# A change to a kernel

A Trainium2 kernel in raw Bass. Each change is traced through the code before it is run; then its result is given, and at the end why.

## The inputs

From the reference program:

~~~python
kernel_name = 'mk_seq_postln_d2_jaxref_r8_1ad02a'
~~~

The reference program's inputs, by name, type and shape:

~~~text
L0_attn_x: float32 [4, 512, 256]
L0_attn_Wq: float32 [256, 256]
L0_attn_Wk: float32 [256, 256]
L0_attn_Wv: float32 [256, 256]
L0_attn_Wo: float32 [256, 256]
L0_attn_Wb: float32 [256, 16]
L0_ffn_amp_w: float32 [256, 256]
L0_ffn_amp_b: float32 [256]
L0_ffn_ph_w: float32 [256, 256]
L0_ffn_ph_b: float32 [256]
L0_ffn_ent_w: float32 [2, 256, 1024]
L0_ffn_ent_b: float32 [2, 1024]
L0_ffn_ent_pw: float32 [2, 1024, 256]
L0_ffn_ent_pb: float32 [2, 256]
L0_ffn_path_w: float32 [2, 2, 256, 256]
L0_ffn_path_b: float32 [2, 2, 256]
L0_ffn_phase: float32 [2, 2, 256]
L0_ffn_ln3_g: float32 [2, 256]
L0_ffn_ln3_b: float32 [2, 256]
L0_ffn_ln4_g: float32 [2, 256]
L0_ffn_ln4_b: float32 [2, 256]
L1_attn_c_attn_w: float32 [288, 256]
L1_attn_c_attn_b: float32 [288]
L1_attn_c_proj_w: float32 [256, 256]
L1_attn_c_proj_b: float32 [256]
L1_ffn_Wg: float32 [256, 8]
L1_ffn_W: float32 [8, 256, 256]
L1_ffn_b: float32 [8, 256]
~~~

## The kernel

This version passes the check below. Parts that the changes do not touch are left out, as marked.

~~~python
from contextlib import ExitStack
import numpy as np
import concourse.bass as bass
from concourse import mybir
ALU = mybir.AluOpType
ACT = mybir.ActivationFunctionType
AX = mybir.AxisListType
F32 = mybir.dt.float32
BF16 = mybir.dt.bfloat16
P = 128
B, N, D, H = 4, 512, 256, 16
HD = D // H
KD = D // P
R = 32
NT = N // R
G4 = 4
NG = NT // G4
HG = H // 4
CH = 16
# ... lines 20 to 30 left out
    def sem(name):
        held.append(nc.alloc_semaphore(prefix + name))
        return held[-1]
    return sem
def bcast(ap, dims):
    return bass.AP(tensor=ap.tensor, offset=ap.offset, ap=[list(ap.ap[0])] + [list(d) for d in dims])
def rows_bcast(dram, offset, n):
    return bass.AP(tensor=dram.tensor, offset=dram.offset + offset, ap=[[0, P], [1, n]])
def phase_qkv(nc, g):
    with ExitStack() as ctx:
        sb = lambda n, s, d=F32: ctx.enter_context(nc.sbuf_tensor(n, s, d))
        sem = semaphores(nc, ctx, "")
# ... lines 43 to 61 left out
        ps = g.ps
# ... lines 63 to 82 left out
        def _(act):
            for j, wd in enumerate((g.Wq, g.Wk, g.Wv)):
                act.dma_start(w[:, :, j * D:(j + 1) * D], wd.rearrange("(k p) n -> p k n", p=P)).then_inc(ld_w, 16)
# ... lines 86 to 104 left out
            for q in range(NG + 1):
# ... lines 106 to 109 left out
                if q < NG:
                    act.wait_ge(v_sb, (q + 1) * G4)
                    gs = slice(q * G4, (q + 1) * G4)
                    nc.scalar.activation(g.beta[:, gs, :], g.beta[:, gs, :], ACT.Exp, scale=-1.0).then_inc(bexp, 1)
# ... lines 114 to 119 left out
                if q < NG:
                    act.wait_ge(ss_ok, q + 1)
                    act.wait_ge(pad_ok, 5)
                    nc.scalar.activation(ss[:, :, :], ss[:, :, :], ACT.Sqrt, bias=g.eps[:, 1:2]).then_inc(rs_ok, 1)
        @block.vector
        def _(dve):
            nc.vector.memset(g.eps[:, 0:1], EPS_LN).then_inc(pad_ok, 1)
            nc.vector.memset(g.eps[:, 1:2], EPS_L2).then_inc(pad_ok, 1)
# ... lines 128 to 130 left out
            def evac(c):
                dve.wait_ge(v_ps, c + 1)
                nc.vector.tensor_copy(g.VK[:, c, :, 0:HD], ps[:, 4 + c % 2, 0:D].rearrange("p (h e) -> p h e", h=H))
                nc.vector.tensor_copy(g.beta[:, c, :], ps[:, 4 + c % 2, D:D + H]).then_inc(v_sb, 1)
            def group(q):
                gs = slice(q * G4, (q + 1) * G4)
                rs = slice(q % 2 * G4, q % 2 * G4 + G4)
                be = g.beta[:, gs, :]
                dve.wait_ge(bexp, q + 1)
                nc.vector.tensor_scalar(be, be, 0.5, 0.5, ALU.mult, ALU.add).then_inc(beta_ok, 1)
# ... lines 141 to 148 left out
                nc.vector.tensor_tensor(t1v, qv, cv, ALU.mult).then_inc(cos_ok, 1)
                dve.wait_ge(beta_ok, 2 * q + 1)
                nc.vector.reciprocal(be, be).then_inc(beta_ok, 1)
# ... lines 152 to 154 left out
                nc.vector.tensor_reduce(ss[:, :, :], t2[:, :, D:].rearrange("p c (h e) -> p c h e", e=HD), AX.X, ALU.add).then_inc(ss_ok, 1)
                dve.wait_ge(sin_ok, 4 * (q + 1))
                dve.wait_ge(cos_ok, q + 1)
                nc.vector.tensor_tensor(qk[:, rs, D:], t1[:, :, D:], t2[:, :, D:], ALU.add).then_inc(rot_ok, 1)
                dve.wait_ge(rs_ok, 2 * q + 1)
                nc.vector.reciprocal(ss[:, :, :], ss[:, :, :]).then_inc(rs_ok, 1)
# ... lines 161 to 163 left out
                nc.vector.tensor_tensor(qp[:, :, :, HD:2 * HD], t1v[:, :, 0:H, :], t2[:, :, 0:D].rearrange("p c (h e) -> p c h e", e=HD), ALU.add).then_inc(rot_ok, 1)
# ... lines 165 to 180 left out
        def _(pool):
            def group(q):
                gs = slice(q * G4, (q + 1) * G4)
                rs = slice(q % 2 * G4, q % 2 * G4 + G4)
# ... lines 185 to 189 left out
                nc.gpsimd.tensor_tensor(t2[:, :, D:], qk[:, rs, D:], qk[:, rs, D:], ALU.mult).then_inc(sq_ok, 1)
                for h in (0, H):
                    if h:
                        pool.wait_ge(ss_ok, q + 1)
                    for lo, hi in ((0, 8), (8, 0)):
                        sv = bcast(sinT[:, gs, lo:lo + 8], [[HD, G4], [0, H], [1, 8]])
                        nc.gpsimd.tensor_tensor(t2v[:, :, h:h + H, lo:lo + 8], qv[:, :, h:h + H, hi:hi + 8], sv, ALU.mult).then_inc(sin_ok, 1)
# ... lines 197 to 202 left out
                nc.gpsimd.tensor_tensor(kn[:, :, :, 0:HD], kv, bcast(ss[:, :, :], [[H, G4], [1, H], [0, HD]]), ALU.mult).then_inc(kn_ok, 1)
                pool.wait_ge(kn_ok, q + 1)
                pool.wait_ge(beta_ok, 2 * q + 2)
                nc.gpsimd.tensor_tensor(g.KBP[:, gs, :, HD:2 * HD], kn[:, :, :, 0:HD], bcast(g.beta[:, gs, :], [[H, G4], [1, H], [0, HD]]), ALU.mult).then_inc(kb_ok, 1)
# ... lines 207 to 260 left out
def phase_delta(nc, g):
    ps = g.ps
    UW = g.KT
    NV, NB2 = 3, 2 * NT
    with ExitStack() as both:
        sb = lambda n, s, d=F32: both.enter_context(nc.sbuf_tensor(n, s, d))
        VA = sb("v_new", [P, NV, H, 2 * HD])
        IS = sb("eye_and_state", [P, 2, B, 2, 2, HD])
# ... lines 269 to 271 left out
def delta_blocks(nc, g, ps, UW, VA, IS, eye, minus, half):
    with ExitStack() as ctx:
        sb = lambda n, s, d=F32: ctx.enter_context(nc.sbuf_tensor(n, s, d))
        sem = semaphores(nc, ctx, "")
# ... lines 276 to 278 left out
        tmp = sb("update", [P, 64 * CH])
# ... lines 280 to 290 left out
        def diagonal(copy, c, b):
            r = slice(R * b, R * b + R)
            src = ps[r, 4 * (c % 2):4 * (c % 2) + 4, :].rearrange("p j (q m) -> p j q m", q=HG)[:, :, :, R * b:R * b + R].rearrange("p j q (f m) -> p j q f m", f=2)
# ... lines 294 to 296 left out
        def load_blocks(eng, q, hf):
            eng.wait_ge(gram_st[q], 16)
            for b in range(B):
                p0 = 2 * NT * b + 8 * q + hf
                src = bass.AP(tensor=g.gram_d.tensor, offset=((R * b + CH * hf) * NT + 4 * q) * 2 * CH * H + hf * CH * H,
                              ap=[[2 * CH * H, 4], [NT * 2 * CH * H, CH], [1, CH * H]])
                eng.dma_start(L[p0:p0 + 7:2, :, :, :].rearrange("p j h i -> p j (h i)"), src).then_inc(l_ok, 16)
        def load_inverse(eng, n, hf):
# ... lines 305 to 309 left out
            for b in range(B):
                r0, p0 = R * b + CH * hf, 2 * NT * b + 4 * n + hf
                src = bass.AP(tensor=g.inv_d.tensor, offset=p0 * CH * CH * H, ap=[[CH * H, CH], [2 * CH * CH * H, 2], [1, CH * H]])
                eng.dma_start(TD[n % ND][r0:r0 + CH, :, 2 * b + hf, :, :].rearrange("p c h i -> p c (h i)"), src).then_inc(td_ld[n % ND], 16)
# ... lines 314 to 338 left out
        def _(dve):
# ... lines 340 to 344 left out
            for j in range(CH - 1):
# ... lines 346 to 354 left out
                nc.vector.tensor_tensor(t, a, tj, ALU.mult).then_inc(t_step, 1)
                dve.wait_ge(t_step, 2 * j + 1)
                nc.vector.tensor_tensor(ti, ti, t, ALU.subtract).then_inc(t_step, 1)
# ... lines 358 to 377 left out
        def _(pool):
# ... lines 379 to 386 left out
            for f in range(2):
                for q in range(2):
                    nc.gpsimd.tensor_copy(IS[:, f, :, :, q, :], bcast(eye[:, :], [[0, B], [HD, 2], [1, HD]])).then_inc(start_ok, 1)
            pool.wait_ge(bh_ok, 1)
            pool.wait_ge(l_ok, 16 * 2 * B * NQ)
            for j0, j1 in zip(LA, LA[1:] + [CH]):
                lj = L[:, j0:j1, :, :].rearrange("p j h i -> p (j h) i")
                nc.gpsimd.tensor_tensor(lj, lj, bcast(bh[:, j0:j1, :], [[1, (j1 - j0) * H], [0, CH]]), ALU.mult).then_inc(la_ok, 1)
# ... lines 395 to 398 left out
        def _(sp):
            sp.wait_ge(g.beta_st, 16)
            for b in range(B):
                for hf in range(2):
                    src = bass.AP(tensor=g.beta_d.tensor, offset=(R * b + CH * hf) * NT * H, ap=[[H, NT], [NT * H, CH], [1, H]])
                    p0 = 2 * NT * b + hf
                    sp.dma_start(bl[p0:p0 + 2 * NT - 1:2, :, :], src).then_inc(bl_ok, 16)
# ... lines 406 to 418 left out
def delta_scan(nc, g, ps, UW, VA, IS, minus, half, NV, NB2):
    with ExitStack() as ctx:
        sem = semaphores(nc, ctx, "")
# ... lines 422 to 453 left out
        def _(dve):
            for s in range(1, NB2):
                for f in range(2):
# ... lines 457 to 459 left out
                    for j in range(2):
                        st = IS[:, f, :, j, :, :].rearrange("p b q e -> p b (q e)")
                        nc.vector.scalar_tensor_tensor(out=st, in0=ps[:, 4 * f:4 * f + 4, 2 * HD * j:2 * HD * (j + 1)], scalar=minus[:, j:j + 1], in1=st,
                                                       op0=ALU.mult, op1=ALU.add).then_inc(is_ok[f], 1)
        @block.scalar
        def _(act):
            for s in range(NB2):
                for f in range(2):
# ... lines 468 to 470 left out
                    nc.scalar.activation(VA[:, s % NV, 8 * f:8 * f + 8, 0:HD].rearrange("p (q x j) e -> p q x j e", q=2, x=2),
                                         ps[:, 4 * f:4 * f + 2, VO:2 * VO].rearrange("p x (q j e) -> p q x j e", q=2, j=2), ACT.Copy,
                                         scale=half[:, s % 2:s % 2 + 1]).then_inc(vn_ok[f], 1)
# ... lines 474 to 509 left out
def phase_attention(nc, g, name, OT, QT, KT, streamed, max_row, va):
    with ExitStack() as ctx:
        sb = lambda n, s, d=F32: ctx.enter_context(nc.sbuf_tensor(f"{name}_{n}", s, d))
        sem = semaphores(nc, ctx, f"{name}_")
        ps = g.ps
# ... lines 515 to 596 left out
        def _(dve):
            nc.vector.memset(mx[:, :, :, :], 0.0).then_inc(zero_ok, 1)
            dve.wait_ge(zero_ok, 1)
            for n, (G, u) in enumerate(ROW_ORDER):
# ... lines 601 to 611 left out
                else:
                    if G >= 2:
                        dve.wait_ge(e_ps, 2 * UNITS * (G - 1))
                    nc.vector.tensor_tensor(QM[:, G % 2, :], QT(b, gq), ps[:, row_bank(G, UNITS, 0), :], ALU.add).then_inc(row_ok, 1)
        @block.scalar
        def _(act):
# ... lines 618 to 621 left out
            for G in range(NGRP):
                for u in range(UNITS):
                    for i in range(2):
# ... lines 625 to 628 left out
                        nc.scalar.activation(PT[:, G % 2, 2 * (u % 2) + i, o:o + w], ps[:, e_bank(G, u, i), 0:w], ACT.Exp, scale=SCALE).then_inc(x_ok, 1)
# ... lines 630 to 633 left out
        def _(pool):
            for G in range(NGRP):
                for u in range(UNITS):
                    for part, (kb, o) in enumerate(KEYS[u // 2]):
# ... lines 638 to 642 left out
class LayerNorm:
    def __init__(self, nc, ctx, name, eps):
        self.nc = nc
        sb = lambda n, s: ctx.enter_context(nc.sbuf_tensor(f"{name}_{n}", s, F32))
        sem = semaphores(nc, ctx, f"{name}_")
        self.eps = eps
        self.st, self.mv, self.sd, self.rs = sb("stats", [P, 4, 6]), sb("mean_var", [P, 4, 2]), sb("std", [P, 4, 1]), sb("rstd", [P, 4, 1])
        self.nm, self.nm_ok = sb("neg_mean_rstd", [P, 4, 1]), sem("neg_mean_rstd_ok")
        self.st_ok, self.mv_ok, self.sd_ok, self.rs_ok, self.y_ok = sem("stats_ok"), sem("mean_var_ok"), sem("std_ok"), sem("rstd_ok"), sem("normalized")
    def stats(self, dve, n, x):
        nc, s = self.nc, n % 4
        if n >= 4:
            dve.wait_ge(self.y_ok, n - 3)
        nc.vector.bn_stats(self.st[:, s, :], x).then_inc(self.st_ok, 1)
    def mean_var(self, dve, n):
        dve.wait_ge(self.st_ok, n + 1)
        self.nc.vector.bn_aggr(self.mv[:, n % 4, :], self.st[:, n % 4, :]).then_inc(self.mv_ok, 1)
    def std(self, act, n):
        act.wait_ge(self.mv_ok, n + 1)
        if n >= 4:
            act.wait_ge(self.rs_ok, n - 3)
        self.nc.scalar.activation(self.sd[:, n % 4, :], self.mv[:, n % 4, 1:2], ACT.Sqrt, bias=self.eps).then_inc(self.sd_ok, 1)
    def rstd(self, dve, n):
        dve.wait_ge(self.sd_ok, n + 1)
        self.nc.vector.reciprocal(self.rs[:, n % 4, :], self.sd[:, n % 4, :]).then_inc(self.rs_ok, 1)
    def shift(self, dve, n):
        s = n % 4
        dve.wait_ge(self.rs_ok, n + 1)
        self.nc.vector.scalar_tensor_tensor(out=self.nm[:, s, :], in0=self.mv[:, s, 0:1], scalar=-1.0, in1=self.rs[:, s, :],
                                            op0=ALU.mult, op1=ALU.mult).then_inc(self.nm_ok, 1)
    def apply_act(self, act, n, out, x):
        s = n % 4
        act.wait_ge(self.nm_ok, n + 1)
        self.nc.scalar.activation(out, x, ACT.Identity, scale=self.rs[:, s, :], bias=self.nm[:, s, :]).then_inc(self.y_ok, 1)
    def apply(self, dve, n, out, x):
        s = n % 4
        dve.wait_ge(self.rs_ok, n + 1)
        self.nc.vector.tensor_scalar(out, x, self.mv[:, s, 0:1], self.rs[:, s, :], ALU.subtract, ALU.mult).then_inc(self.y_ok, 1)
def phase_out_proj(nc, g, name, OT, load_w, bias):
    with ExitStack() as ctx:
        sb = lambda n, s, d=F32: ctx.enter_context(nc.sbuf_tensor(f"{name}_{n}", s, d))
        sem = semaphores(nc, ctx, f"{name}_")
        ps = g.ps
# ... lines 686 to 688 left out
        o_ps, rec_ok, on_ok, t_ps, t_sb, y_ps, u_ok, b_ok = (sem("rows_psum"), sem("inv_sum_ok"), sem("heads_ok"), sem("headsT_psum"), sem("headsT_sbuf"),
                                                           sem("proj_psum"), sem("residual_added"), sem("bias_added"))
        w_ld = sem("w_loaded")
        ln = LayerNorm(nc, ctx, name, g.eps[:, 0:1])
# ... lines 693 to 698 left out
        def _(pe):
            def rows(c):
                if c >= 2:
                    pe.wait_ge(on_ok, c - 1)
                for q in range(HG):
                    last = nc.tensor.transpose(ps[:, c % 2, q * P:(q + 1) * P], OT[:, q, c, :], g.idf[:, :])
                last.then_inc(o_ps, 1)
            def headsT(c):
# ... lines 707 to 709 left out
                for k in range(KD):
                    last = nc.tensor.transpose(ps[:, 2 + c % 2, k * P:(k + 1) * P], on[:, c % 2, k * P:(k + 1) * P], g.idf[:, :])
                last.then_inc(t_ps, 1)
            def project(c):
# ... lines 714 to 716 left out
                if c >= 2:
                    pe.wait_ge(u_ok, c - 1)
                for k in range(KD):
                    last = nc.tensor.matmul(ps[:, 4 + c % 2, 0:D], onT[:, c % 2, k, :], W[:, k, :], start=(k == 0), stop=(k == KD - 1))
                last.then_inc(y_ps, 1)
# ... lines 722 to 730 left out
        def _(dve):
            def heads(c):
                dve.wait_ge(o_ps, c + 1)
                if c >= 2:
                    dve.wait_ge(t_ps, c - 1)
                v = ps[:, c % 2, :].rearrange("p (h e) -> p h e", h=H)
                nc.vector.reciprocal(rec[:, c % 2, :], v[:, :, HD]).then_inc(rec_ok, 1)
                dve.wait_ge(rec_ok, c + 1)
                nc.vector.tensor_tensor(on[:, c % 2, :].rearrange("p (h e) -> p h e", h=H), v[:, :, 0:HD],
                                        bcast(rec[:, c % 2, :], [[1, H], [0, HD]]), ALU.mult).then_inc(on_ok, 1)
            def residual(c):
                dve.wait_ge(y_ps, c + 1)
                if bias is not None:
                    dve.wait_ge(b_ok, c + 1)
                nc.vector.tensor_tensor(g.X[:, c, :], g.X[:, c, :], ps[:, 4 + c % 2, 0:D], ALU.add).then_inc(u_ok, 1)
            for c in range(NT + 4):
                if 4 <= c:
                    ln.rstd(dve, c - 4)
                if 2 <= c < NT + 2:
                    residual(c - 2)
                if c < NT:
                    heads(c)
                if 2 <= c < NT + 2:
                    dve.wait_ge(u_ok, c - 1)
                    ln.stats(dve, c - 2, g.X[:, c - 2, :])
                if 4 <= c:
                    ln.apply(dve, c - 4, g.X[:, c - 4, :], g.X[:, c - 4, :])
                if 2 <= c < NT + 2:
                    ln.mean_var(dve, c - 2)
        @block.scalar
        def _(act):
            for c in range(NT):
                act.wait_ge(t_ps, c + 1)
                if c >= 2:
                    act.wait_ge(y_ps, c - 1)
                nc.scalar.copy(onT[:, c % 2, :, :], ps[:, 2 + c % 2, 0:KD * P].rearrange("p (k m) -> p k m", k=KD)).then_inc(t_sb, 1)
                if c >= 3:
                    ln.std(act, c - 3)
            for c in range(NT - 3, NT):
                ln.std(act, c)
        @block.gpsimd
        def _(pool):
            if bias is not None:
                for c in range(NT):
                    nc.gpsimd.tensor_tensor(g.X[:, c, :], g.X[:, c, :], bias[:, :], ALU.add).then_inc(b_ok, 1)
def alloc_ffn_weights(nc, g, ctx):
    F4 = 4 * D
    sb = lambda n, s: ctx.enter_context(nc.sbuf_tensor(f"wt_{n}", s, F32))
    g.ew, g.epw, g.eb = sb("ent_w", [P, 2, KD, F4]), sb("ent_pw", [P, 2, F4 // P, D]), sb("ent_b", [2 * F4 // P, P])
    g.pw, g.ph, g.pb = sb("path_w", [P, 2, 2, KD, D]), sb("phase", [P, 2, 4 * D]), sb("path_b", [P, 4 * D])
def load_ffn_weights(sp, g):
    d = g.d
    sp.dma_start(g.ph[:, 0, :], rows_bcast(d["L0_ffn_phase"], 0, 4 * D)).then_inc(g.phase_ld, 16)
    for l in range(2):
        sp.dma_start(g.ew[:, l, :, :], d["L0_ffn_ent_w"][l].rearrange("(k p) n -> p k n", p=P)).then_inc(g.ffn_ld, 16)
        sp.dma_start(g.epw[:, l, :, :], d["L0_ffn_ent_pw"][l].rearrange("(k p) n -> p k n", p=P)).then_inc(g.ffn_ld, 16)
        for q in range(2):
            sp.dma_start(g.pw[:, l, q, :, :], d["L0_ffn_path_w"][l, q].rearrange("(k p) n -> p k n", p=P)).then_inc(g.ffn_ld, 16)
    sp.dma_start(g.eb[:, :], d["L0_ffn_ent_b"].rearrange("l (k p) -> (l k) p", p=P)).then_inc(g.ffn_ld, 16)
    sp.dma_start(g.pb[:, :], rows_bcast(d["L0_ffn_path_b"], 0, 4 * D)).then_inc(g.ffn_ld, 16)
    sp.dma_start(g.Wap[:, :, 0:D], d["L0_ffn_amp_w"].rearrange("(k p) n -> p k n", p=P)).then_inc(g.ffn_ld, 16)
    sp.dma_start(g.Wap[:, :, D:], d["L0_ffn_ph_w"].rearrange("(k p) n -> p k n", p=P)).then_inc(g.ffn_ld, 16)
    sp.dma_start(g.bap[:, 0:D], rows_bcast(d["L0_ffn_amp_b"], 0, D)).then_inc(g.ffn_ld, 16)
    sp.dma_start(g.bap[:, D:], rows_bcast(d["L0_ffn_ph_b"], 0, D)).then_inc(g.ffn_ld, 16)
# ... lines 795 to 802 stand in the diff
    with ExitStack() as ctx:
        sb = lambda n, s, d=F32: ctx.enter_context(nc.sbuf_tensor(f"wt_{n}", s, d))
        sem = semaphores(nc, ctx, f"wt_")
# ... lines 806 to 818 stand in the diff
            n = [0]
            def step(ins):
# ... lines 821 to 826 stand in the diff
            step(nc.vector.tensor_scalar(kk[:, :], kk[:, :], MAGIC, None, ALU.add))
            step(nc.vector.tensor_scalar(kk[:, :], kk[:, :], -MAGIC, None, ALU.add))
            c1 = 6.28125
            c2 = float((np.array([2 * PI - c1], np.float32).view(np.uint32) & np.uint32(0xFFFFF000)).view(np.float32)[0])
            c3 = 2 * PI - c1 - c2
            for cc in (c1, c2, c3):
                step(nc.vector.scalar_tensor_tensor(out=p0, in0=kk[:, :], scalar=-cc, in1=p0, op0=ALU.mult, op1=ALU.add))
            step(nc.vector.tensor_scalar(p0, p0, 3.1415925, -3.1415925, ALU.min, ALU.max))
            step(nc.vector.scalar_tensor_tensor(out=p1, in0=p0, scalar=-1.0, in1=p0, op0=ALU.mult, op1=ALU.min))
            step(nc.vector.tensor_scalar(p1, p1, PI / 2, None, ALU.add))
            dve.wait_ge(sin_ok, 1)
            step(nc.vector.tensor_tensor(p0, p0, p1, ALU.add))
            dve.wait_ge(ld, 16 * NLD)
            for l in range(2):
                mod = [p0[:, (2 * l + q) * D:(2 * l + q + 1) * D] for q in range(2)]
# ... lines 842 to 855 stand in the diff
            nc.scalar.activation(ph[:, :, :], ph[:, :, :], ACT.Sin).then_inc(sin_ok, 1)
            for i in range(2 * KF + 1):
                act.wait_ge(tp, i + 1)
                if i < 2 * KF:
                    l, k = i // KF, i % KF
                    nc.scalar.copy(ewT[:, l, k, :], ps[:, i % 4, 0:D]).then_inc(te, 1)
                else:
                    nc.scalar.copy(ebT[:, :], ps[:, i % 4, 0:2 * KF]).then_inc(te, 1)
        @block.tensor
        def _(pe):
            pe.wait_ge(ld, 16 * NLD)
            for i in range(2 * KF + 1):
                if i >= 4:
                    pe.wait_ge(te, i - 3)
                if i < 2 * KF:
                    l, k = i // KF, i % KF
                    for m in range(KD):
                        last = nc.tensor.transpose(ps[:, i % 4, m * P:(m + 1) * P], ew[:, l, m, k * P:(k + 1) * P], g.idf[:, :])
                else:
# ... lines 875 to 890 stand in the diff
        sem = semaphores(nc, ctx, f"ffn_")
        ps = g.ps
# ... lines 893 to 906 stand in the diff
        @block.tensor
        def _(pe):
            def xpose(n):
                if n >= 2:
                    pe.wait_ge(t_sb, n - 1)
                if n < NT:
# ... lines 913 to 922 stand in the diff
            def dense(n):
                pe.wait_ge(t_sb, n + 1)
                if n < NT:
                    if n >= 2:
                        pe.wait_ge(z_ok, n - 1)
                    for k in range(KD):
                        last = nc.tensor.matmul(ps[:, 2 + n % 2, :], xT[:, n % 4, k, :], g.Wap[:, k, :], start=(k == 0), stop=(k == KD - 1))
                    last.then_inc(z_ps, 1)
                else:
                    m = n - NT
                    if m >= 4:
                        pe.wait_ge(u_ok, m - 3)
                    for k in range(KD):
                        last = nc.tensor.matmul(ps[:, 4 + m % 4, 0:D], xT[:, n % 4, k, :], g.Wst[:, m // NT, k, :], start=(k == 0), stop=(k == KD - 1))
                    last.then_inc(y_ps, 1)
            xpose(0)
            for n in range(NT + NH):
                if n + 1 < NT + NH and n != NT - 1:
                    xpose(n + 1)
                dense(n)
                if n == NT - 1:
                    xpose(NT)
        @block.scalar
        def _(act):
            def evac(n):
                act.wait_ge(t_ps, n + 1)
                if 4 <= n < NT + 4:
                    act.wait_ge(z_ps, n - 3)
# ... lines 951 to 959 stand in the diff
                gs = slice(q * G4, (q + 1) * G4)
                act.wait_ge(z_ok, (q + 1) * G4)
                nc.scalar.activation(Z[:, gs, 0:D], Z[:, gs, 0:D], ACT.Sigmoid).then_inc(sg_ok, 1)
                nc.scalar.activation(Z[:, gs, D:], Z[:, gs, D:], ACT.Tanh).then_inc(sg_ok, 1)
            act.wait_ge(c_ok, 1)
            for q in range(NG):
                gs = slice(q * G4, (q + 1) * G4)
# ... lines 967 to 982 stand in the diff
            for n in range(NT):
                dve.wait_ge(z_ps, n + 1)
                nc.vector.tensor_tensor(Z[:, n, :], ps[:, 2 + n % 2, :], g.bap[:, :], ALU.add).then_inc(z_ok, 1)
            for q in range(NG):
                gs = slice(q * G4, (q + 1) * G4)
                dve.wait_ge(sg_ok, 2 * (q + 1))
                nc.vector.tensor_scalar(Z[:, gs, D:], Z[:, gs, D:], 3.1415925, None, ALU.mult).then_inc(ar_ok, 1)
                dve.wait_ge(ar_ok, 2 * q + 1)
# ... lines 991 to 1026 stand in the diff
                gs = slice(q * G4, (q + 1) * G4)
# ... lines 1028 to 1056 stand in the diff
    for j in range(2):
        sp.dma_start(g.ca[:, j, :], w[j * P:(j + 1) * P, :]).then_inc(g.l1_ld, 16)
    sp.dma_start(g.ca[0:2 * HD, 2, :], w[D:NO, :]).then_inc(g.l1_ld, 16)
    sp.dma_start(g.cp[:, :, :], d["L1_attn_c_proj_w"].rearrange("(k p) n -> p k n", p=P)).then_inc(g.l1_ld, 16)
    cb = d["L1_attn_c_attn_b"]
    sp.dma_start(g.qk_bias[:, :], g.slot_one_d).then_inc(g.l1_ld, 16)
    sp.wait_ge(g.l1_ld, 16 * 5)
    for j in range(4):
        for x in range(HG + 1):
            o = HD * (4 * x + j) if x < HG else D
            sp.dma_start(g.qk_bias[SLOT * j:SLOT * j + HD, x:x + 1], bass.AP(tensor=cb.tensor, offset=o, ap=[[1, HD], [1, 1]])).then_inc(g.l1_ld, 16)
    sp.dma_start(g.v_bias[:, :], rows_bcast(cb, D + HD, HD)).then_inc(g.l1_ld, 16)
    sp.dma_start(g.cpb[:, :], rows_bcast(d["L1_attn_c_proj_b"], 0, D)).then_inc(g.l1_ld, 16)
L1_LOADS = 5 + 4 * (HG + 1) + 2
def phase_l1_qkv(nc, g):
    with ExitStack() as ctx:
        sb = lambda n, s, d=F32: ctx.enter_context(nc.sbuf_tensor(f"l1q_{n}", s, d))
        sem = semaphores(nc, ctx, f"l1q_")
        ps = g.ps
# ... lines 1076 to 1079 left out
        pad_ok, w_ps, w_sb, t_ps, t_sb, q_ps, q_sb, v_ps, v_ok, one = (
# ... lines 1081 to 1084 left out
        def _(pe):
            pe.wait_ge(ld, 16 * L1_LOADS)
            for j in range(5):
# ... lines 1088 to 1090 left out
                for k in range(KD):
                    src = ca[0:n, j, k * P:(k + 1) * P] if j < 3 else cp[:, j - 3, k * P:(k + 1) * P]
                    last = nc.tensor.transpose(ps[:, j % 2, k * P:k * P + n], src, g.idf[0:n, 0:n])
                last.then_inc(w_ps, 1)
            for c in range(NT):
                if c >= 2:
                    pe.wait_ge(t_sb, c - 1)
                for k in range(KD):
                    last = nc.tensor.transpose(ps[:, 2 + c % 2, k * P:(k + 1) * P], g.X[:, c, k * P:(k + 1) * P], g.idf[:, :])
                last.then_inc(t_ps, 1)
# ... lines 1101 to 1116 left out
        def _(act):
            act.wait_ge(pad_ok, 1)
            for j in range(5):
                act.wait_ge(w_ps, j + 1)
                src = ps[:, j % 2, 0:KD * P].rearrange("p (k m) -> p k m", k=KD)
                if j < 2:
                    nc.scalar.copy(wq[:, :, 2 * j:2 * j + 2, :, 0:HD].rearrange("p k x j e -> p k (x j) e"), src.rearrange("p k (h e) -> p k h e", e=HD)).then_inc(w_sb, 1)
                elif j == 2:
                    nc.scalar.copy(wq[:, :, HG, :, 0:HD], bass.AP(tensor=src.tensor, offset=src.offset, ap=[list(src.ap[0]), [P, KD], [0, 4], [1, HD]]))
                    nc.scalar.copy(wv[:, :, :], src[:, :, HD:2 * HD]).then_inc(w_sb, 2)
                else:
                    nc.scalar.copy(g.cpT[:, :, (j - 3) * P:(j - 2) * P], src).then_inc(w_sb, 1)
            for c in range(NT):
                act.wait_ge(t_ps, c + 1)
                nc.scalar.copy(xT[:, :, :, c * R:(c + 1) * R], ps[:, 2 + c % 2, 0:KD * P].rearrange("p (k b i) -> p k b i", k=KD, b=B)).then_inc(t_sb, 1)
            for u in range(NU):
# ... lines 1133 to 1135 left out
                nc.scalar.activation(dst, ps[:, 4 + u % 2, :], ACT.Identity, bias=g.qk_bias[:, x:x + 1]).then_inc(q_sb, 1)
        @block.vector
        def _(dve):
# ... lines 1139 to 1142 left out
            nc.vector.tensor_tensor(g.VA1[:, :, 0:HD], ps[:, 6, 0:16 * HD].rearrange("p (t e) -> p t e", e=HD), bcast(vb[:, :], [[0, 16], [1, HD]]), ALU.add).then_inc(v_ok, 1)
def phase_moe(nc, g):
    with ExitStack() as ctx:
        sb = lambda n, s, d=F32: ctx.enter_context(nc.sbuf_tensor(f"moe_{n}", s, d))
        sem = semaphores(nc, ctx, f"moe_")
        ps = g.ps
# ... lines 1149 to 1154 left out
        NB = 4
        acc = sb("acc", [P, NB, D])
        or_ok, t_ps, t_sb, l_ps, gt, ex_ok, cb_ok, ct_ps, ct_sb, b_ps, y_ps, a_ok = (
            sem("order_ok"), sem("xT_psum"), sem("xT_sbuf"), sem("logits_psum"), sem("gate_steps"), sem("exps_ok"), sem("combine_ok"),
            sem("combineT_psum"), sem("combineT_sbuf"), sem("bias_psum"), sem("expert_psum"), sem("accumulated"))
        st = g.out_stored
        ln = LayerNorm(nc, ctx, "moeln", g.eps[:, 0:1])
# ... lines 1162 to 1166 left out
        def _(sp):
            for c in range(NT):
                sp.wait_ge(ln.y_ok, c + 1)
                for b in range(B):
                    sp.dma_start(g.out[b, c * R:(c + 1) * R, :], g.X[R * b:R * b + R, c, :]).then_inc(st, 16)
            sp.wait_ge(st, 16 * B * NT)
        @block.tensor
        def _(pe):
            def experts(c):
                for e2 in range(NE2):
# ... lines 1177 to 1185 left out
                    last.then_inc(y_ps, 1)
# ... lines 1187 to 1190 left out
            for c in range(NT):
                if c >= 2:
                    pe.wait_ge(t_sb, c - 1)
                for k in range(KD):
                    last = nc.tensor.transpose(ps[:, c % 2, k * P:(k + 1) * P], g.X[:, c, k * P:(k + 1) * P], g.idf[:, :])
                last.then_inc(t_ps, 1)
# ... lines 1197 to 1205 left out
            for q in range(NG):
                if q >= 2:
                    pe.wait_ge(ct_sb, q - 1)
                for j in range(G4):
                    last = nc.tensor.transpose(ps[0:E, q % 2, j * P:(j + 1) * P], cb[:, q * G4 + j, :], g.idf[:, :])
# ... lines 1211 to 1217 left out
        def _(act):
            for c in range(NT):
                act.wait_ge(t_ps, c + 1)
# ... lines 1221 to 1226 left out
            for c in range(NT):
                ln.std(act, c)
# ... lines 1229 to 1233 left out
        def _(dve):
            per_tile = lambda t: bcast(t[:, :], [[1, NT], [0, E]])
# ... lines 1236 to 1238 left out
            nc.vector.tensor_reduce(mxl[:, :], lg[:, :, :], AX.X, ALU.max).then_inc(gt, 1)
            dve.wait_ge(gt, 2)
            nc.vector.tensor_tensor(lg[:, :, :], lg[:, :, :], per_tile(mxl), ALU.subtract).then_inc(gt, 1)
            dve.wait_ge(gt, 3)
            dve.wait_ge(or_ok, E)
            nc.vector.scalar_tensor_tensor(out=rk[:, :, :], in0=lg[:, :, :], scalar=0.0, in1=bcast(order[:, :], [[0, NT], [1, E]]),
                                           op0=ALU.is_equal, op1=ALU.mult).then_inc(gt, 1)
            dve.wait_ge(gt, 4)
            nc.vector.tensor_reduce(first[:, :], rk[:, :, :], AX.X, ALU.max).then_inc(gt, 1)
# ... lines 1248 to 1250 left out
            nc.vector.tensor_reduce(sm[:, :], pr[:, :, :], AX.X, ALU.add).then_inc(gt, 1)
            dve.wait_ge(gt, 7)
            nc.vector.reciprocal(sm[:, :], sm[:, :]).then_inc(gt, 1)
            dve.wait_ge(gt, 8)
            nc.vector.tensor_tensor(cb[:, :, :], rk[:, :, :], per_tile(sm), ALU.mult).then_inc(cb_ok, 1)
            dve.wait_ge(cb_ok, 1)
            def add(c):
                s = c % NB
                dve.wait_ge(b_ps, c + 1)
                if c >= NB:
                    dve.wait_ge(ln.y_ok, c - NB + 1)
                nc.vector.tensor_tensor(acc[:, s, :], g.X[:, c, :], ps[:, c % 2, 0:D], ALU.add).then_inc(a_ok, 1)
                for e in range(E):
                    n = c * NE2 + e // 2
                    if e % 2 == 0:
                        dve.wait_ge(y_ps, n + 1)
                    dve.wait_ge(a_ok, NA * c + e + 1)
                    nc.vector.scalar_tensor_tensor(out=acc[:, s, :], in0=ps[:, YB[n % len(YB)], (e % 2) * D:(e % 2 + 1) * D], scalar=cb[:, c, e:e + 1],
                                                   in1=acc[:, s, :], op0=ALU.mult, op1=ALU.add).then_inc(a_ok, 1)
                dve.wait_ge(a_ok, NA * (c + 1))
                ln.stats(dve, c, acc[:, s, :])
            def normalize(c):
                ln.rstd(dve, c)
                ln.apply(dve, c, g.X[:, c, :], acc[:, c % NB, :])
            for c in range(NT):
                add(c)
                ln.mean_var(dve, c)
                if c:
                    normalize(c - 1)
            normalize(NT - 1)
def program(nc, g, upto=99):
    with ExitStack() as ctx:
        sb = lambda n, s, d=F32: ctx.enter_context(nc.sbuf_tensor(n, s, d))
        g.ps = ctx.enter_context(nc.psum_tensor("psum", [P, 8, 512], F32))
        g.out_stored = ctx.enter_context(nc.semaphore("output_stored"))
        g.X = sb("x_rows", [P, NT, D])
        g.idf = sb("identity", [P, P])
        g.forever = ctx
        g.eps = sb("epsilons", [P, 2])
# ... lines 1290 to 1297 left out
        with ExitStack() as c2:
            sb2 = lambda n, s, d=F32: c2.enter_context(nc.sbuf_tensor(n, s, d))
            g.VK = sb2("v_and_k_rows", [P, NT, H, 2 * HD])
            g.KBP = sb2("kb_slot_rows", [P, NT, H, SLOT])
            g.KT = sb2("kT", [P, HG, NT, P])
            g.beta = sb2("beta", [P, NT, H])
# ... lines 1304 to 1310 left out
        g.qk_bias, g.v_bias = sb("qk_bias", [P, HG + 1]), sb("v_bias", [P, HD])
        g.l1_ld, g.ffn_ld, g.phase_ld = (ctx.enter_context(nc.semaphore(n)) for n in ("l1_params_loaded", "ffn_params_loaded", "ffn_phase_loaded"))
        with ExitStack() as c2:
            OT = c2.enter_context(nc.sbuf_tensor("l0_heads_out", [P, HG, NT, P], F32))
            with g.ring:
                phase_attention(nc, g, "l0", OT, lambda b, gq: g.QS[:, b % g.NS, gq, :], lambda b, gq: g.KS[:, b % g.NS, gq, :], True, 0,
                                lambda b, kb, h: g.VN[:, b, kb, 32 * h:32 * h + 32])
            sb2 = lambda n, s, d=F32: c2.enter_context(nc.sbuf_tensor(n, s, d))
# ... lines 1319 to 1325 stand in the diff
                if sp is not None:
                    sp.dma_start(Wo[:, :, :], g.Wo.rearrange("(k p) n -> p k n", p=P)).then_inc(s, 16)
                    load_ffn_weights(sp, g)
                return Wo
            with raw_weights:
                phase_out_proj(nc, g, "l0p", OT, load_wo, None)
                if upto <= 3:
                    return
                phase_weights(nc, g)
# ... lines 1335 to 1339 left out
        with ExitStack() as c2:
            sb2 = lambda n, s, d=F32: c2.enter_context(nc.sbuf_tensor(n, s, d))
            OT = sb2("l1_heads_out", [P, HG, NT, P])
            g.cpT, g.VA1 = sb2("c_projT", [P, KD, D]), sb2("v1_rows", [P, B * 4, 2 * HD])
# ... lines 1344 to 1348 left out
            def load_cp(sp, s):
                if sp is not None:
                    sp.sem_inc(s, 16)
# ... lines 1352 to 1402 left out
~~~

## The check

Each version is built for the chip and then run in the instruction-level simulator with its race detector on. The run must end, and the outputs must be finite and agree with the reference within bounds. A version can fail by a data race, a semaphore race, a deadlock, NaN or inf, wrong values, a read of memory that it has not written, or a refusal by the build. The simulator fills memory that was never written with NaN and refuses most reads of bytes that still belong to an earlier tile.

## Change 1, to the kernel above

~~~diff
--- before.py
+++ after.py
@@ -795,8 +795,13 @@
     for l in range(2):
         sp.dma_start(g.bst[:, 2 * l, :], rows_bcast(d["L0_ffn_ent_pb"], l * D, D)).then_inc(g.ffn_ld, 16)
         for s, (gm, bt) in enumerate((("ln3_g", "ln3_b"), ("ln4_g", "ln4_b"))):
-            sp.dma_start(g.gam[:, 2 * l + s, :], rows_bcast(d["L0_ffn_" + gm], l * D, D)).then_inc(g.ffn_ld, 16)
-            sp.dma_start(g.bet[:, 2 * l + s, :], rows_bcast(d["L0_ffn_" + bt], l * D, D)).then_inc(g.ffn_ld, 16)
+            for x, n in enumerate((gm, bt)):
+                if 2 * l + s < 3:
+                    for k in range(KD):
+                        src = bass.AP(tensor=d["L0_ffn_" + n].tensor, offset=l * D + k * P, ap=[[1, P], [1, 1]])
+                        sp.dma_start(g.gb_col[:, x, 2 * l + s, k:k + 1], src).then_inc(g.ffn_ld, 16)
+                else:
+                    sp.dma_start(g.gb_last[:, x, :], rows_bcast(d["L0_ffn_" + n], l * D, D)).then_inc(g.ffn_ld, 16)
 def phase_weights(nc, g):
     F4 = 4 * D
     KF = F4 // P
@@ -806,13 +811,15 @@
         ps = g.ps
         ew, epw, eb, pw, ph, pb = g.ew, g.epw, g.eb, g.pw, g.ph, g.pb
         ewT, ebT, kk = sb("ent_wT", [P, 2, KF, D]), sb("ent_bT", [P, 2 * KF]), sb("turns", [P, 4 * D])
+        wm, bm = sb("weight_means", [P, 4, KD]), sb("bias_means", [P, 4])
         ld, ldp = g.ffn_ld, g.phase_ld
         mod_st, sin_ok, tp, te, wp, we = (sem("modulation"), sem("sines"), sem("transposed"), sem("evacuated"), sem("product"), sem("product_out"))
+        raw, bb_ps = [sem(f"raw_weights{s}") for s in range(4)], [sem(f"beta_product{s}") for s in range(4)]
         block = ctx.enter_context(nc.Block())
         @block.sync
         def _(sp):
             load_l1_qkv(sp, g)
-        NLD = 8 + 6 + 10
+        NLD = 8 + 6 + 16
         @block.vector
         def _(dve):
             p0, p1 = ph[:, 0, :], ph[:, 1, :]
@@ -821,6 +828,23 @@
                 n[0] += 1
                 ins.then_inc(mod_st, 1)
                 dve.wait_ge(mod_st, n[0])
+            def fold(s):
+                w, b = g.Wst[:, s, :, :], g.bst[:, s, :]
+                if s:
+                    dve.wait_ge(bb_ps[s], 1)
+                    step(nc.vector.tensor_tensor(b, b, ps[:, 7, (s % 2) * D:(s % 2 + 1) * D], ALU.add))
+                nc.vector.tensor_reduce(wm[:, s, :], w, AX.X, ALU.add).then_inc(mod_st, 1)
+                n[0] += 1
+                step(nc.vector.tensor_reduce(bm[:, s:s + 1], b, AX.X, ALU.add))
+                nc.vector.tensor_scalar(wm[:, s, :], wm[:, s, :], 1.0 / D, None, ALU.mult).then_inc(mod_st, 1)
+                n[0] += 1
+                step(nc.vector.tensor_scalar(bm[:, s:s + 1], bm[:, s:s + 1], 1.0 / D, None, ALU.mult))
+                for k in range(KD):
+                    if s:
+                        nc.vector.tensor_scalar(w[:, k, :], w[:, k, :], wm[:, s, k:k + 1], g.gb_col[:, 0, s - 1, k:k + 1], ALU.subtract, ALU.mult)
+                    else:
+                        nc.vector.tensor_scalar(w[:, k, :], w[:, k, :], wm[:, s, k:k + 1], None, ALU.subtract)
+                nc.vector.tensor_scalar(b, b, bm[:, s:s + 1], None, ALU.subtract)
             dve.wait_ge(ldp, 16)
             MAGIC = 12582912.0
             step(nc.vector.tensor_scalar(kk[:, :], p0, 1.0 / (2 * PI), None, ALU.mult))
@@ -842,14 +866,22 @@
                 for q in range(2):
                     step(nc.vector.tensor_tensor(pw[:, l, q, :, :], pw[:, l, q, :, :], bcast(mod[q], [[0, KD], [1, D]]), ALU.mult))
                 step(nc.vector.tensor_tensor(g.Wst[:, 2 * l + 1, :, :], pw[:, l, 0, :, :], pw[:, l, 1, :, :], ALU.add))
+                for k in range(KD):
+                    wd = g.Wst[:, 2 * l + 1, k, k * P:(k + 1) * P]
+                    nc.vector.tensor_tensor(wd, wd, g.idf[:, :], ALU.add).then_inc(raw[2 * l + 1], 1)
             step(nc.vector.tensor_tensor(pb[:, :], pb[:, :], p0, ALU.mult))
             for l in range(2):
                 step(nc.vector.tensor_tensor(g.bst[:, 2 * l + 1, :], pb[:, 2 * l * D:(2 * l + 1) * D], pb[:, (2 * l + 1) * D:(2 * l + 2) * D], ALU.add))
             for l in range(2):
                 dve.wait_ge(wp, 3 * l + 3)
                 for k in range(KD):
-                    nc.vector.tensor_copy(g.Wst[:, 2 * l, k, :], ps[:, 4 + k, 0:D]).then_inc(we, 1)
-                nc.vector.tensor_tensor(g.bst[:, 2 * l, :], g.bst[:, 2 * l, :], ps[:, 6, 0:D], ALU.add).then_inc(we, 1)
+                    nc.vector.tensor_copy(g.Wst[:, 2 * l, k, :], ps[:, 4 + k, 0:D]).then_inc(raw[2 * l], 1)
+                step(nc.vector.tensor_tensor(g.bst[:, 2 * l, :], g.bst[:, 2 * l, :], ps[:, 6, 0:D], ALU.add))
+                nc.vector.sem_inc(we, 1)
+                dve.wait_ge(raw[2 * l], 2)
+                dve.wait_ge(raw[2 * l + 1], 2)
+                fold(2 * l)
+                fold(2 * l + 1)
         @block.scalar
         def _(act):
             act.wait_ge(mod_st, 9)
@@ -875,16 +907,25 @@
                     last = nc.tensor.transpose(ps[:, i % 4, 0:2 * KF], eb[:, :], g.idf[0:2 * KF, 0:2 * KF])
                 last.then_inc(tp, 1)
             pe.wait_ge(te, 2 * KF + 1)
+            def beta_product(s):
+                pe.wait_ge(raw[s], 2)
+                for k in range(KD):
+                    last = nc.tensor.matmul(ps[:, 7, (s % 2) * D:(s % 2 + 1) * D], bcast(g.gb_col[:, 1, s - 1, k:k + 1], [[0, P]]), g.Wst[:, s, k, :],
+                                            start=(k == 0), stop=(k == KD - 1))
+                last.then_inc(bb_ps[s], 1)
             for l in range(2):
                 if l:
-                    pe.wait_ge(we, 3)
+                    pe.wait_ge(we, 1)
                 for m in range(KD):
                     for k in range(KF):
-                        last = nc.tensor.matmul(ps[:, 4 + m, 0:D], ewT[:, l, k, m * P:(m + 1) * P], epw[:, l, k, :], start=(k == 0), stop=(k == KF - 1))
-                    last.then_inc(wp, 1)
+                        nc.tensor.matmul(ps[:, 4 + m, 0:D], ewT[:, l, k, m * P:(m + 1) * P], epw[:, l, k, :], start=(k == 0), stop=False)
+                    nc.tensor.matmul(ps[:, 4 + m, m * P:(m + 1) * P], g.idf[:, :], g.idf[:, :], start=False, stop=True).then_inc(wp, 1)
                 for k in range(KF):
                     last = nc.tensor.matmul(ps[:, 6, 0:D], bcast(ebT[:, l * KF + k:l * KF + k + 1], [[0, P]]), epw[:, l, k, :], start=(k == 0), stop=(k == KF - 1))
                 last.then_inc(wp, 1)
+                if l:
+                    beta_product(2 * l)
+                beta_product(2 * l + 1)
 def phase_ffn(nc, g):
     with ExitStack() as ctx:
         sb = lambda n, s, d=F32: ctx.enter_context(nc.sbuf_tensor(f"ffn_{n}", s, d))
@@ -893,14 +934,14 @@
         ST = 4
         xT = sb("xT", [P, 4, KD, P])
         Z = sb("amp_phase", [P, NT, 2 * D])
-        Hh = sb("h_rows", [P, NT, D])
+        U = sb("u_rows", [P, NT, D])
         tb = sb("cos_arg", [P, 2, G4, D])
-        NB = 6
-        hb = sb("residual", [P, NB, D])
         pih = sb("half_pi", [P, 1])
+        st, mv, sd, rs = sb("stats", [P, 4, 6]), sb("mean_var", [P, 4, 2]), sb("std", [P, 4, 1]), sb("rstd", [P, ST, NT])
         t_ps, t_sb, z_ps, z_ok, sg_ok, ar_ok, sn_ok, h0_ok, c_ok = (sem("xT_psum"), sem("xT_sbuf"), sem("z_psum"), sem("z_rows"), sem("sigmoid_tanh"),
                                                                   sem("sine_args"), sem("sines"), sem("h_sum"), sem("const"))
-        hb_ok, y_ps, u_ok, sc_ok, h_ok, fx_ok = (sem("h_plus_bias"), sem("y_psum"), sem("u_ok"), sem("scaled"), sem("h_ok"), sem("x_plus_h"))
+        y_ps, u_ok, st_ok, mv_ok, sd_ok, r_ok, hz_ok, xb_ok, fx_ok = (sem("y_psum"), sem("u_ok"), sem("stats_ok"), sem("mean_var_ok"), sem("std_ok"), sem("rstd_ok"),
+                                                                      sem("h_rows"), sem("x_plus_beta"), sem("x_plus_h"))
         ln = LayerNorm(nc, ctx, "ffnln", g.eps[:, 0:1])
         block = ctx.enter_context(nc.Block())
         NH = ST * NT
@@ -913,10 +954,10 @@
                     src = g.X[:, n, :]
                 elif n < 2 * NT:
                     pe.wait_ge(h0_ok, 2 * ((n - NT) // G4 + 1))
-                    src = Hh[:, n - NT, :]
+                    src = U[:, n - NT, :]
                 else:
-                    pe.wait_ge(h_ok, n - 2 * NT + 1)
-                    src = Hh[:, n % NT, :]
+                    pe.wait_ge(u_ok, n - 2 * NT + 1)
+                    src = U[:, n % NT, :]
                 for k in range(KD):
                     last = nc.tensor.transpose(ps[:, n % 2, k * P:(k + 1) * P], src[:, k * P:(k + 1) * P], g.idf[:, :])
                 last.then_inc(t_ps, 1)
@@ -951,9 +992,11 @@
                 elif n >= NT + 4:
                     act.wait_ge(y_ps, n - NT - 3)
                 nc.scalar.copy(xT[:, n % 4, :, :], ps[:, n % 2, 0:KD * P].rearrange("p (k m) -> p k m", k=KD)).then_inc(t_sb, 1)
-            def normalize(m):
-                x = hb[:, m % NB, :] if m < NH else g.X[:, m - NH, :]
-                ln.apply_act(act, m, x, x)
+            def std(m):
+                act.wait_ge(mv_ok, m + 1)
+                if m >= 4:
+                    act.wait_ge(r_ok, m - 3)
+                nc.scalar.activation(sd[:, m % 4, :], mv[:, m % 4, 1:2], ACT.Sqrt, bias=g.eps[:, 0:1]).then_inc(sd_ok, 1)
             for n in range(NT):
                 evac(n)
             for q in range(NG):
@@ -967,16 +1010,20 @@
                 act.wait_ge(ar_ok, 2 * (q + 1))
                 nc.scalar.activation(Z[:, gs, D:], Z[:, gs, D:], ACT.Sin).then_inc(sn_ok, 1)
                 nc.scalar.activation(tb[:, q % 2, :, :], tb[:, q % 2, :, :], ACT.Sin, bias=pih[:, 0:1]).then_inc(sn_ok, 1)
-            for n in range(NT, NT + NH):
-                evac(n)
-                if n >= NT + 3:
-                    ln.std(act, n - NT - 3)
-                if n >= NT + 4:
-                    normalize(n - NT - 4)
-            for m in range(NH - 3, NH + NT):
-                ln.std(act, m)
-                normalize(m - 1)
-            normalize(NH + NT - 1)
+            for m in range(NH + 3):
+                if m < NH:
+                    evac(NT + m)
+                if 3 <= m:
+                    std(m - 3)
+                if m >= NH - NT + 6:
+                    ln.std(act, m - (NH - NT + 6))
+                if m >= NH - NT + 7:
+                    c = m - (NH - NT + 7)
+                    ln.apply_act(act, c, g.X[:, c, :], g.X[:, c, :])
+            for c in range(NT - 3, NT):
+                ln.std(act, c)
+                ln.apply_act(act, c - 1, g.X[:, c - 1, :], g.X[:, c - 1, :])
+            ln.apply_act(act, NT - 1, g.X[:, NT - 1, :], g.X[:, NT - 1, :])
         @block.vector
         def _(dve):
             nc.vector.memset(pih[:, :], PI / 2).then_inc(c_ok, 1)
@@ -991,36 +1038,56 @@
                 if q >= 2:
                     dve.wait_ge(h0_ok, 2 * (q - 1))
                 nc.vector.scalar_tensor_tensor(out=tb[:, q % 2, :, :], in0=Z[:, gs, D:], scalar=-1.0, in1=Z[:, gs, D:], op0=ALU.mult, op1=ALU.min).then_inc(ar_ok, 1)
-            def residual(m):
+            def stage(m):
+                s, c = m // NT, m % NT
+                dve.wait_ge(y_ps, m + 1)
+                y = ps[:, 4 + m % 4, 0:D]
+                if s == 0:
+                    nc.vector.tensor_tensor(U[:, c, :], y, g.bst[:, s, :], ALU.add).then_inc(u_ok, 1)
+                else:
+                    dve.wait_ge(r_ok, m - NT + 1)
+                    nc.vector.scalar_tensor_tensor(out=U[:, c, :], in0=y, scalar=rs[:, s - 1, c:c + 1], in1=g.bst[:, s, :], op0=ALU.mult, op1=ALU.add).then_inc(u_ok, 1)
+            def stats(m):
+                dve.wait_ge(u_ok, m + 1)
+                if m >= 4:
+                    dve.wait_ge(mv_ok, m - 3)
+                nc.vector.bn_stats(st[:, m % 4, :], U[:, m % NT, :]).then_inc(st_ok, 1)
+            def mean_var(m):
+                dve.wait_ge(st_ok, m + 1)
+                if m >= 4:
+                    dve.wait_ge(sd_ok, m - 3)
+                nc.vector.bn_aggr(mv[:, m % 4, :], st[:, m % 4, :]).then_inc(mv_ok, 1)
+            def rstd(m):
+                dve.wait_ge(sd_ok, m + 1)
+                nc.vector.reciprocal(rs[:, m // NT, m % NT:m % NT + 1], sd[:, m % 4, :]).then_inc(r_ok, 1)
+            def last_rows(c):
+                dve.wait_ge(r_ok, NH - NT + c + 1)
+                nc.vector.scalar_tensor_tensor(out=U[:, c, :], in0=U[:, c, :], scalar=rs[:, ST - 1, c:c + 1], in1=g.gb_last[:, 0, :], op0=ALU.mult, op1=ALU.mult).then_inc(hz_ok, 1)
+            for m in range(NH + 8):
                 if m < NH:
-                    dve.wait_ge(y_ps, m + 1)
-                    dve.wait_ge(hb_ok, m + 1)
-                    nc.vector.tensor_tensor(hb[:, m % NB, :], hb[:, m % NB, :], ps[:, 4 + m % 4, 0:D], ALU.add).then_inc(u_ok, 1)
-            def stats(m):
+                    stage(m)
+                if 3 <= m < NH + 3:
+                    rstd(m - 3)
                 if m < NH:
-                    dve.wait_ge(u_ok, m + 1)
-                    ln.stats(dve, m, hb[:, m % NB, :])
-                else:
-                    dve.wait_ge(fx_ok, m - NH + 1)
-                    ln.stats(dve, m, g.X[:, m - NH, :])
-            def scale(m):
+                    stats(m)
+                c = m - (NH - NT) - 3
+                if 0 <= c < NT:
+                    last_rows(c)
+                c = m - (NH - NT) - 7
+                if 0 <= c:
+                    ln.rstd(dve, c)
+                c = m - (NH - NT) - 5
+                if 0 <= c < NT:
+                    dve.wait_ge(fx_ok, c + 1)
+                    ln.stats(dve, c, g.X[:, c, :])
                 if m < NH:
-                    dve.wait_ge(ln.y_ok, m + 1)
-                    dve.wait_ge(t_ps, NT + m + 1)
-                    nc.vector.tensor_tensor(Hh[:, m % NT, :], hb[:, m % NB, :], g.gam[:, m // NT, :], ALU.mult).then_inc(sc_ok, 1)
-            for m in range(NH + NT + 2):
-                if m < NH + NT:
-                    residual(m)
-                if m >= 2:
-                    ln.rstd(dve, m - 2)
-                if m < NH + NT:
-                    stats(m)
-                if m >= 2:
-                    ln.shift(dve, m - 2)
-                if m >= 3:
-                    scale(m - 3)
-                if m < NH + NT:
-                    ln.mean_var(dve, m)
+                    mean_var(m)
+                c = m - (NH - NT) - 7
+                if 0 <= c:
+                    ln.shift(dve, c)
+                c = m - (NH - NT) - 5
+                if 0 <= c < NT:
+                    ln.mean_var(dve, c)
         @block.gpsimd
         def _(pool):
             for q in range(NG):
@@ -1028,29 +1095,14 @@
                 pool.wait_ge(sn_ok, 2 * (q + 1))
                 nc.gpsimd.tensor_tensor(tb[:, q % 2, :, :], tb[:, q % 2, :, :], Z[:, gs, D:], ALU.add).then_inc(h0_ok, 1)
                 pool.wait_ge(h0_ok, 2 * q + 1)
-                nc.gpsimd.tensor_tensor(Hh[:, gs, :], tb[:, q % 2, :, :], Z[:, gs, 0:D], ALU.mult).then_inc(h0_ok, 1)
-            def add_bias(m):
-                if m >= NB:
-                    pool.wait_ge(sc_ok, m - NB + 1)
-                if m < NT:
-                    pool.wait_ge(h0_ok, 2 * (m // G4 + 1))
-                else:
-                    pool.wait_ge(h_ok, m - NT + 1)
-                nc.gpsimd.tensor_tensor(hb[:, m % NB, :], Hh[:, m % NT, :], g.bst[:, m // NT, :], ALU.add).then_inc(hb_ok, 1)
-            def add_beta(m):
-                pool.wait_ge(sc_ok, m + 1)
-                nc.gpsimd.tensor_tensor(Hh[:, m % NT, :], Hh[:, m % NT, :], g.bet[:, m // NT, :], ALU.add).then_inc(h_ok, 1)
-            def final_sum(c):
-                pool.wait_ge(h_ok, NH - NT + c + 1)
-                nc.gpsimd.tensor_tensor(g.X[:, c, :], g.X[:, c, :], Hh[:, c, :], ALU.add).then_inc(fx_ok, 1)
-            for m in range(NB - 1):
-                add_bias(m)
-            for m in range(NH):
-                add_beta(m)
-                if m + NB - 1 < NH:
-                    add_bias(m + NB - 1)
-                if m >= NH - NT:
-                    final_sum(m - (NH - NT))
+                nc.gpsimd.tensor_tensor(U[:, gs, :], tb[:, q % 2, :, :], Z[:, gs, 0:D], ALU.mult).then_inc(h0_ok, 1)
+            pool.wait_ge(t_ps, NT)
+            for c in range(NT):
+                nc.gpsimd.tensor_tensor(g.X[:, c, :], g.X[:, c, :], g.gb_last[:, 1, :], ALU.add).then_inc(xb_ok, 1)
+            for c in range(NT):
+                pool.wait_ge(hz_ok, c + 1)
+                pool.wait_ge(xb_ok, c + 1)
+                nc.gpsimd.tensor_tensor(g.X[:, c, :], g.X[:, c, :], U[:, c, :], ALU.add).then_inc(fx_ok, 1)
 def load_l1_qkv(sp, g):
     d, NO = g.d, D + 2 * HD
     w = d["L1_attn_c_attn_w"]
@@ -1319,7 +1371,7 @@
             Wo = sb2("l0_wo", [P, KD, D])
             g.Wap, g.bap = sb2("w_amp_phase", [P, KD, 2 * D]), sb2("b_amp_phase", [P, 2 * D])
             g.Wst, g.bst = sb2("w_stages", [P, 4, KD, D]), sb2("b_stages", [P, 4, D])
-            g.gam, g.bet = sb2("ln_gamma", [P, 4, D]), sb2("ln_beta", [P, 4, D])
+            g.gb_col, g.gb_last = sb2("ln_gamma_beta_columns", [P, 2, 3, KD]), sb2("last_gamma_beta", [P, 2, D])
             raw_weights = ExitStack()
             alloc_ffn_weights(nc, g, raw_weights)
             def load_wo(sp, s):
~~~

### Trace

1. The diff in order.
 - `load_ffn_weights`: `gam`/`bet` rows become `gb_col` columns and `gb_last` rows.
 - `phase_weights`: adds `wm`, `bm`, `raw`, `bb_ps`; `NLD` becomes 30; adds `fold(s)`; adds the identity to the stage weights; `we` now counts by one `sem_inc`; `beta_product` writes bank 7 in halves.
 - `phase_ffn`: `U` replaces `Hh` and `hb`; adds `st`, `mv`, `sd`, `rs` and new semaphores; rewrites the scalar, vector and gpsimd loops.
 - `program`: allocates `gb_col` and `gb_last` in place of `gam` and `bet`.

2. Does `NLD` match the loads? Per layer there are `ew`, `epw` and two `pw`, so 8 in all. Six follow (`eb`, `pb`, two `Wap`, two `bap`). Two `bst` loads, 3 stages x 2 tensors x KD=2 = 12 column loads, and 2 `gb_last` loads make 16. The total of 30 equals `8 + 6 + 16`. PE and DVE wait `16 * NLD` before reading `gb_col`. Each column source is 128 values at `l * D + k * P`, and the destination is [128,1]. Counts and bytes agree.

3. Is `fold` ordered on its own engine? The two reduces bump `mod_st` twice and `n` twice, and `step` waits for the total. The two scalings do the same. `w` is read after `raw[2 * l] >= 2` and `raw[2 * l + 1] >= 2`, each fed by KD=2 increments. For s=1, 2 and 3 the in-place overwrite of `Wst` follows `bb_ps[s] >= 1`, so PE has finished its raw read. These reads and writes are ordered.

4. Can PE and DVE block each other in `phase_weights`? For l=0, PE posts `wp` 3, then `beta_product(1)` needs `raw[1]`=2, produced before the `wp` wait. DVE copies banks 4 and 5, adds bank 6, waits on `mod_st`, and executes `sem_inc(we, 1)`. PE resumes at `we >= 1`. The Vector queue is strict FIFO, and the wait covers the last of the three reads. For l=1, `raw[2]` follows `wp >= 6` and releases `beta_product(2)`. No cycle appears.

5. Is bank 7 touched by two engines at once? `beta_product(2)` fills columns 0:256 and posts `bb_ps[2]`. PE goes directly to `beta_product(3)`, whose `raw[3] >= 2` was met long before, and writes columns 256:512. DVE in `fold(2)` then reads `ps[:, 7, 0:256]`. No byte is shared, but the bank and quadrants are, and nothing orders the two. The Trainium skill's PSUM page says TensorE writes and VectorE reads of one bank and quadrant collide even at disjoint columns. This is a possible bank conflict, dependent on overlap and on the detector's treatment.

6. Do the folded values agree? `W + I` carries the residual. Subtracting the row mean and multiplying by the previous gamma gives a centred product, and `beta @ (W + I)` uses raw weights. The stage computes `y * rs + b`, and the end applies the last gamma and beta. The identity matmul covers columns m*128 to (m+1)*128 of bank 4+m with `start=False`, adding onto bits already set. The algebra holds.

7. Main `phase_ffn` loops: NT=16, ST=4, NH=64. At m=0 DVE waits `y_ps` 1 and writes `U[:, 0]`; PE's transpose of that row precedes the product. At m=20 it waits `y_ps` 21 and `r_ok` 5, the reciprocal of row 4 of stage 0, issued at trip 7. PE's `xpose(36)` waits `u_ok` 5. Bank 4+m%4 is reused after `u_ok` m-3. `mean_var(20)` waits `sd_ok` 17, posted at scalar trip 19. All are satisfiable. `rs` rows are separate per stage, and `sd` reuse waits on `r_ok`.

8. Residual sum: Pool waits `t_ps` 16 before changing X, which covers the sixteen PE transposes of X. It adds beta, then waits `hz_ok` and `xb_ok` before adding U. `last_rows(c)` runs on DVE trip 51+c, just after `rstd(48 + c)`. The `ln.stats(c)` of trip 53+c waits `fx_ok` c+1. That chain is ordered.

9. Final LayerNorm on ScalarE: `range(NH + 3)` ends at m=66. `ln.std` starts at m = 64-16+6 = 54, so the loop gives c=0 to 12. The tail `range(NT - 3, NT)` gives c=13, 14 and 15. `ln.sd_ok` is therefore incremented 16 times. `apply_act` covers c=0 to 11 in the loop, 12 to 14 in the tail, and then 15.

10. Does the vector side ask for the same sixteen? `for m in range(NH + 8)` runs m=0 to 71. The line is `c = m - (NH - NT) - 7` with only `if 0 <= c:`. Trip 55 gives c=0, trip 70 gives c=15, and trip 71 gives c = 71-48-7 = 16. The stats and mean_var blocks carry `c < NT`, but the rstd and shift blocks do not.

11. Does anything supply row 16? `ln.rstd(dve, 16)` executes `dve.wait_ge(self.sd_ok, n + 1)`, that is 17. Only `LayerNorm.std` increments this semaphore, and `ln` is created locally with the name `ffnln`. Step 9 counted 16 increments. No other printed engine in this phase calls `ln.std`. The vector queue waits for ever at trip 71, and the block cannot end.

12. Weighing: the surplus trip stops the vector engine on every schedule. The unordered bank 7 access comes earlier in the program but depends on timing and on how a disjoint-column conflict is judged. The certain fault ranks first, so the forecast is a hang, with a bank conflict as the alternative.

Verdict before the run: it deadlocks (chance of passing: 3 in 100).

### Result

The version failed with a data race.

~~~text
PsumBankConflict: PSUM bank conflict (core 0): DVE READ(psum) and the earlier PE WRITE(psum) both use PSUM bank 7, partitions 0-31, and nothing orders them: the earlier instruction is PE instruction #3867 and engine DVE is only synchronized with PE instructions through #3865.
Prior Instruction I-7953 :  PE Matmult out=[dt.float32@psum_set+3840:[[4096, 128], [1, 256]]] in=[dt.float32@w_stages_set+1792:[[2048, 128], [1, 256]], dt.float32@ln_gamma_beta_columns_set+11:[[12, 128], [0, 128]]] start_tensor_calc=False stop_tensor_calc=True tile_size=(128, 128) tile_position=(0, 0)  update:S[wt_beta_product3]++1
Current Instruction I-7781 : DVE TensorTensor wait:S[wt_beta_product2]>=1 out=[dt.float32@b_stages_set+512:[[1024, 128], [1, 256]]] in=[dt.float32@b_stages_set+512:[[1024, 128], [1, 256]], dt.float32@psum_set+3584:[[4096, 128], [1, 256]]] op=AluOpType.add  update:S[wt_modulation]++1
~~~

## Trying a fix

Step 5 found it: PE #3867, `beta_product(3)`, writes bank 7 columns 256:512, while DVE I-7781, in `fold(2)`, reads 0:256 and is synchronized only through #3865. Each product needs its own bank. Step 11's surplus trip 71 is mended too.

~~~diff
--- before.py
+++ after.py
@@ -833,5 +833,5 @@
                 if s:
                     dve.wait_ge(bb_ps[s], 1)
-                    step(nc.vector.tensor_tensor(b, b, ps[:, 7, (s % 2) * D:(s % 2 + 1) * D], ALU.add))
+                    step(nc.vector.tensor_tensor(b, b, ps[:, s, 0:D], ALU.add))
                 nc.vector.tensor_reduce(wm[:, s, :], w, AX.X, ALU.add).then_inc(mod_st, 1)
                 n[0] += 1
@@ -911,5 +911,5 @@
                 pe.wait_ge(raw[s], 2)
                 for k in range(KD):
-                    last = nc.tensor.matmul(ps[:, 7, (s % 2) * D:(s % 2 + 1) * D], bcast(g.gb_col[:, 1, s - 1, k:k + 1], [[0, P]]), g.Wst[:, s, k, :],
+                    last = nc.tensor.matmul(ps[:, s, 0:D], bcast(g.gb_col[:, 1, s - 1, k:k + 1], [[0, P]]), g.Wst[:, s, k, :],
                                             start=(k == 0), stop=(k == KD - 1))
                 last.then_inc(bb_ps[s], 1)
@@ -1064,5 +1064,5 @@
                 dve.wait_ge(r_ok, NH - NT + c + 1)
                 nc.vector.scalar_tensor_tensor(out=U[:, c, :], in0=U[:, c, :], scalar=rs[:, ST - 1, c:c + 1], in1=g.gb_last[:, 0, :], op0=ALU.mult, op1=ALU.mult).then_inc(hz_ok, 1)
-            for m in range(NH + 8):
+            for m in range(NH + 7):
                 if m < NH:
                     stage(m)
~~~

Products 1, 2 and 3 land in banks 1, 2 and 3. PE's wait for `te` at `2 * KF + 1` retires ScalarE's reads there, and each fold waits for its own product. The vector loop now ends at m=70, so `ln.rstd` and `ln.shift` stop at row 15, matching sixteen `ln.std` calls. The remaining risk is a fault in the reworked `phase_ffn` or a value error, neither of which the recount shows. Chance of passing: 86 in 100.

The patched version passed the check.

The run confirms conflict-free banks 1 to 3 and an ended loop; the change from `NH + 8` to `NH + 7` was not tested alone, and the patched version was not run on a chip. The patch cures the fault with no added wait, giving up only the shared bank. "Each product needs its own bank" is too strong: `raw[2]` already orders `fold(1)`'s read before product 2. "Each fold waits" excepts `fold(0)`.

## Why change 1 failed

The rule that decides the case comes from the message and from the Trainium skill's PSUM page: two engines are kept apart by bank and quadrant, not by address. Before the change, PE held back layer 1 with `pe.wait_ge(we, 3)` until DVE had read banks 4 to 6, and no product went to bank 7.

A chip would be harmed too if the accesses overlap in time (not run): the same page measured this pairing as `PSUM_COLLISION`, with wrong data for colliding readers.

The second fault is one of counts: a wait may ask for no more increments than its semaphore receives, so `ln.rstd` may not be called for more rows than `ln.std` is.

The trace in hindsight. Step 12 went wrong. Step 5 had the exact pair, and step 12 ranked it lower because it "depends on timing", as if the detector needed a real overlap. The message says "nothing orders them", which is a matter of semaphores. The skill's rule of bank and quadrant already settled the disjoint columns.

Step 12 noted that the bank 7 access comes earlier in the program but gave this no weight: `phase_weights(nc, g)` comes before the feed-forward phase, so its conflict is met before a hang there.

The hang of steps 10 and 11 recounts correctly, but the failing run stopped at the earlier conflict and no run showed it. The patched version does not have it: `range(NH + 7)` ends at trip 70, c = 15.

To carry over. When a change puts two PE products in different columns of one PSUM bank, check that the reader of the first is ordered with the write of the second. Treat an unordered pair of engines in one bank and quadrant as a failure, and rank it against a later hang by which phase comes first.
